# A change to a kernel

A Trainium2 kernel in raw Bass. Each change is traced through the code before it is run; then its result is given, and at the end why.

## The inputs

From the reference program:

~~~python
kernel_name = 'mk_xattn_seq_d4_seqx_r8_c7eb1f'
~~~

The reference program's inputs, by name, type and shape:

~~~text
x: float32 [4, 256, 256]
ctx_2048: float32 [4, 256, 256]
mask_BxS2_ik0: int32 [4, 256]
mask_1x1xSxS2_fc1: float32 [1, 1, 256, 256]
mask_Bx1xSxS2_ff1: float32 [4, 1, 256, 256]
mask_Bx1xSxS2_ff0: float32 [4, 1, 256, 256]
L0_xattn_q_w: float32 [256, 256]
L0_xattn_q_b: float32 [256]
L0_xattn_kv_w: float32 [256, 512]
L0_xattn_kv_b: float32 [512]
L0_xattn_out_w: float32 [256, 256]
L0_xattn_out_b: float32 [256]
L0_xattn_postnorm_w: float32 [256]
L0_xattn_mlp_w1: float32 [256, 1024]
L0_xattn_mlp_b1: float32 [1024]
L0_xattn_mlp_w2: float32 [1024, 256]
L0_xattn_mlp_b2: float32 [256]
L1_xattn_ln1_scale: float32 [256]
L1_xattn_ln1_offset: float32 [256]
L1_xattn_wq1: float32 [256, 2048]
L1_xattn_bq1: float32 [2048]
L1_xattn_wk1: float32 [256, 2048]
L1_xattn_bk1: float32 [2048]
L1_xattn_wv1: float32 [256, 2048]
L1_xattn_bv1: float32 [2048]
L1_xattn_wo1: float32 [2048, 256]
L1_xattn_bo1: float32 [256]
L1_xattn_bias_k1: float32 [1, 1, 16, 128]
L1_xattn_bias_v1: float32 [1, 1, 16, 128]
L1_xattn_ln2_scale: float32 [256]
L1_xattn_ln2_offset: float32 [256]
L1_xattn_wq2: float32 [256, 2048]
L1_xattn_bq2: float32 [2048]
L1_xattn_wk2: float32 [256, 2048]
L1_xattn_bk2: float32 [2048]
L1_xattn_wv2: float32 [256, 2048]
L1_xattn_bv2: float32 [2048]
L1_xattn_wo2: float32 [2048, 256]
L1_xattn_bo2: float32 [256]
L1_xattn_bias_k2: float32 [1, 1, 16, 128]
L1_xattn_bias_v2: float32 [1, 1, 16, 128]
L1_xattn_ln_mlp_scale: float32 [256]
L1_xattn_ln_mlp_offset: float32 [256]
L1_xattn_w_fc1: float32 [256, 1024]
L1_xattn_b_fc1: float32 [1024]
L1_xattn_w_fc2: float32 [1024, 256]
L1_xattn_b_fc2: float32 [256]
L2_xattn_ln1_s: float32 [256]
L2_xattn_ln1_b: float32 [256]
L2_xattn_w_qkv: float32 [256, 768]
L2_xattn_b_qkv: float32 [768]
L2_xattn_w_ao: float32 [256, 256]
L2_xattn_b_ao: float32 [256]
L2_xattn_ln2_s: float32 [256]
L2_xattn_ln2_b: float32 [256]
L2_xattn_w_q: float32 [256, 256]
L2_xattn_b_q: float32 [256]
L2_xattn_w_kv: float32 [256, 512]
L2_xattn_b_kv: float32 [512]
L2_xattn_w_co: float32 [256, 256]
L2_xattn_b_co: float32 [256]
L2_xattn_ln3_s: float32 [256]
L2_xattn_ln3_b: float32 [256]
L2_xattn_w1: float32 [256, 1024]
L2_xattn_b1: float32 [1024]
L2_xattn_w2: float32 [1024, 256]
L2_xattn_b2: float32 [256]
L3_xattn_Wq: float32 [256, 256]
L3_xattn_bq: float32 [256]
L3_xattn_Wk: float32 [256, 64]
L3_xattn_bk: float32 [64]
L3_xattn_Wv: float32 [256, 64]
L3_xattn_bv: float32 [64]
L3_xattn_Wo: float32 [256, 256]
L3_xattn_bo: float32 [256]
L3_xattn_gamma: float32 [256]
L3_xattn_beta: float32 [256]
~~~

## The kernel

This version passes the check below. Parts that the changes do not touch are left out, as marked.

~~~python
from contextlib import ExitStack
import concourse.bass as bass
from concourse import mybir
ALU = mybir.AluOpType
ACT = mybir.ActivationFunctionType
AX = mybir.AxisListType
F32 = mybir.dt.float32
I32 = mybir.dt.int32
P = 128
B = 4
T = 256
D = 256
KT = D // P
QT = T // P
F = 4 * D
FT = F // P
QUAD = 4
PROBS = 8
TURNED = 12
BIG = -1.0e30
# ... lines 21 to 26 stand in the diff
KQ_BANK, T_BANK, PV_BANK, V_BANK, Y_BANK = 2, 4, 6, 7, [3, 5]
K1 = T + 1
COLS = ["q0", "k0", "b10", "post", "ln1s", "ln1o", "ln2s", "ln2o", "lnms", "lnmo", "b11",
        "l2s1", "l2b1", "q2", "k2", "l2s2", "l2b2", "q2c", "k2c", "l2s3", "l2b3", "b12", "q3", "k3",
        "bq1", "bk1", "key1", "bq2", "bk2", "key2"]
WIDTHS = dict.fromkeys(COLS, KT) | dict.fromkeys(["b10", "b11", "b12"], FT) | {"k3": 1} | dict.fromkeys(
    ["bq1", "bk1", "key1", "bq2", "bk2", "key2"], G1 * H1)
ROWS = ["v0", "o0", "m0", "o1", "o2", "m1", "v2", "o2s", "v2c", "o2c", "m2", "v3", "o3", "gamma", "beta"]
COL_AT = {n: sum(WIDTHS[m] for m in COLS[:i]) for i, n in enumerate(COLS)}
# ... lines 36 to 42 stand in the diff
        return self.at(name, turn, max(k, 0))
class Part:
    def __init__(self, name, b, vrow, orow, w, self_kv, before, norm):
        self.name, self.b, self.vrow, self.orow, self.w, self.self_kv = name, b, vrow, orow, w, self_kv
# ... lines 47 to 57 stand in the diff
        self.vqs = 2 * self.tile_vqs
        self.units = QUAD * self.vqs
        self.count = len(parts) * self.units
        self.tiles = 2 * len(parts)
        self.ktiles = 2 if res == 2 else 1
        self.vw = 256 if res == 2 else 64
        self.uses = self._bank_uses()
    def unit(self, u):
        p, n = divmod(u, self.units)
        i, n = divmod(n, QUAD * self.tile_vqs)
        half, n = divmod(n, QUAD * self.res)
        return p, i, half, n // QUAD, n % QUAD
    def pv_slot(self, vq):
        return QUAD * vq + 10
    def tile_slot(self, tile):
        return self.pv_slot((tile + 1) * self.tile_vqs - 1)
    def y_slot(self, p):
        return self.tile_slot(2 * p + 1) + 4
# ... lines 76 to 89 stand in the diff
        return got + [p for p, x in enumerate(self.parts) if x.norm != "l3" and self.norm_slot(p) == slot]
    def _bank_uses(self):
        out = [(n, 0) for n in self.loads()]
        for slot in range(self.last_slot() + 1):
            out += [("n", p) for p in self.normed(slot)]
            out += [("y", p) for p in range(len(self.parts)) if self.y_slot(p) == slot]
            out += self.projected(slot)
        return out
    def use(self, what, p):
        return self.uses.index((what, p))
    def proj(self, what, p):
        return sum(w != "n" for w, _ in self.uses[:self.use(what, p) + 1])
    def bank_of(self, m):
        return [7, 6, 4, 5, 7][m] if m < len(self.loads()) else 7
    def before(self, m):
        same = [x for x in range(m) if self.bank_of(x) == self.bank_of(m)]
        return self.uses[same[-1]] if same else None
    def evacuated(self, what, p):
        by_scalar = what[0] == "k"
# ... lines 109 to 125 stand in the diff
    l1m=("ln", 1e-5, "lnms", "lnmo", "s"), l21=("ln", 1e-5, "l2s1", "l2b1", "s"),
    l22=("ln", 1e-5, "l2s2", "l2b2", "s"), l23=("ln", 1e-5, "l2s3", "l2b3", "s"), l3t=("raw", 0.0, None, None, "s"),
    l3=("last", 1e-6, None, None, None))
ADDED = [("a0", 0), ("a0", 1), ("a0", 2), ("m0", 0), ("a0", 3), ("m0", 1), ("m0", 2), ("m0", 3)] + [
    (n, b) for n in ("b11", "b12", "m1", "a2") for b in range(B)] + [
    ("a2c", b) for b in range(B)] + [("m2", b) for b in range(B)] + [("a3", b) for b in range(B)]
def build(nc, a):
    ctx = ExitStack()
    with ctx:
# ... lines 135 to 137 left out
        def sem(name):
            if name not in sems:
                sems[name] = ctx.enter_context(nc.semaphore(name))
            return sems[name]
# ... lines 142 to 145 left out
        hT = sb("hT", [P, B, KT, T])
        ctxT = sb("ctxT", [P, B, KT, T])
# ... lines 148 to 152 left out
        w_qkv = [sb(f"w_qkv{i}", [P, 3, KT, D]) for i in range(2)]
        w_o = [sb(f"w_o{i}", [P, 2, D]) for i in range(2)]
        w_m1 = sb("w_m1", [P, KT, F])
        w_m2 = sb("w_m2", [P, FT, D])
        g_qkv = [sb("g_qkv", [P, 3, KT, H1 * P])]
# ... lines 158 to 178 left out
        n = 3 * KT * H1 * P
        g_qkv.append(flat[:, 0:n].rearrange("p (w k d) -> p w k d", w=3, k=KT))
# ... lines 181 to 198 left out
        def row(name):
            return rows[:, ROWS.index(name), :]
        def row2(name):
            return rows[:, ROWS.index(name):ROWS.index(name) + 1, :].to_broadcast([P, QT, D])
        def both(b):
            return slice(b * QT, (b + 1) * QT)
        base = {}
# ... lines 206 to 212 stand in the diff
            uses = [w for w, _ in c.uses if w != "n"]
            return stage(1, dict(
                a_maskin0=0 if c.name == "0" else 32, a_maskin1=0 if c.name == "0" else 32, a_mask=5 if c.name == "2" else B,
                a_proj=len(uses), a_kout=sum(w[0] == "k" for w in uses), a_pout=sum(w[0] != "k" for w in uses), a_scores=units,
                a_masked=units if c.kinds == "mult" else 0, a_max=units, a_exp=units, a_t=units,
                a_tout=units - copies, a_toutv=copies, a_pv=units // QUAD, a_inv=tiles, a_recip=tiles, a_rt=tiles,
                a_rout=tiles, a_oout=tiles, a_yout=len(c.parts)))
# ... lines 220 to 225 left out
        def mlp_stage():
            return stage(B, dict(m_h=FT, m_gelu=FT, m_y=1, m_out=1))
        def wide_stage():
            return stage(1, dict(b_kqp=HEADS, b_kq=HEADS, b_vp=2 * UNITS, b_v=2 * UNITS, b_scores=2 * HEADS, b_rmax=HEADS,
                                 b_negmax=HEADS, b_exp=HEADS, b_recip=HEADS, b_probs=HEADS, b_t=HEADS, b_tout=HEADS,
                                 b_pv=HEADS, b_oout=HEADS, b_yh=HEADS, b_yout=UNITS, c_key=G1, c_keyout=G1,
# ... lines 232 to 234 left out
        S["a0"] = small_stage(SMALL[0])
        S["m0"] = mlp_stage()
        S["b11"] = wide_stage()
        S["b12"] = wide_stage()
        S["m1"] = mlp_stage()
        S["a2"] = small_stage(SMALL[1])
        S["m2"] = mlp_stage()
# ... lines 242 to 252 stand in the diff
        block = ctx.enter_context(nc.Block())
        @block.sync
# ... lines 255 to 262 stand in the diff
            load(marks[2][:, :], a["marks2"], "s_first")
            load(marks[4][:, :], a["marks4"], "s_first")
            load(ctxT[:, 0, :, :], a["ctxT"][0], "s_ctx")
            load(mask_i[:, :, :].rearrange("p b t -> p (b t)"), a["mask"].to_broadcast([P, B * T]), "s_mask")
            load(rows[:, 0:2, :].rearrange("p r d -> p (r d)"), a["rows"][:, 0:2 * D].to_broadcast([P, 2 * D]), "s_const")
            load(ident[:, :], a["ident"], "s_const")
            load(w_o[0][:, :, :], a["wo_0"], "s_const")
            load(x_rows[:, :, :], a["x"], "s_const")
# ... lines 271 to 276 stand in the diff
            def group_weights(j, g):
                bs, side = S[f"b1{j}"], g % 2
                before, n = (bs, g - 1) if g >= 2 else (S["b11"], G1 - 1 + g) if j == 2 else (None, 0)
                if before:
                    sp.wait_ge(sem("b_kqp"), before.at("b_kqp", 0, n * HEADS // G1))
                    sp.wait_ge(sem("b_vp"), before.at("b_vp", 0, n * 2 * B))
                load(g_qkv[side][:, :, :, :], a[f"g{j}"][g], f"c_qkv{side}")
                if before:
                    sp.wait_ge(sem("b_v"), before.at("b_v", 0, n * 2 * B))
                load(g_bv[:, side, :], a[f"gbv{j}"][g].to_broadcast([P, H1 * P]), f"c_bv{side}")
                if before:
                    sp.wait_ge(sem("b_yh"), before.at("b_yh", 0, n * HEADS // G1))
                    sp.wait_ge(sem("c_key"), before.at("c_key", 0, n))
                load(g_o[side][:, :, :], a[f"go{j}"][g], f"c_o{side}")
                load(g_key_v[:, side, :, :], a[f"gkey{j}"][g], f"c_o{side}")
            def mask_load(st, what, b, count):
                side = (b + 1) % 2
                sp.wait_ge(sem("a_max"), count)
# ... lines 295 to 297 left out
            sp.wait_ge(sem("a_scores"), end("a0", "a_scores"))
            group_weights(1, 1)
            sp.wait_ge(sem("m_y"), end("m0", "m_y", B))
# ... lines 301 to 303 left out
            sp.wait_ge(sem("a_yout"), end("a0", "a_yout"))
# ... lines 305 to 307 left out
            a2, a3, n2, n3 = S["a2"], S["a3"], SMALL[1].units, SMALL[2].units
# ... lines 309 to 311 left out
            sp.wait_ge(sem("m_y"), end("m1", "m_y", B))
            mlp_weights(2)
            mask_load(a2, "2c", 1, a2.at("a_max", 0, 4 * n2))
            sp.wait_ge(sem("a_yout"), a2.at("a_yout", 0, 4))
# ... lines 316 to 323 left out
            for b in range(B):
                sp.wait_ge(sem("l_out"), S["l3"].at("l_out", 0, b + 1))
                sp.dma_start(a["out"][b], z[:, both(b), :]).then_inc(sem("l_store"), 16)
            sp.wait_ge(sem("l_store"), end("l3", "l_store"))
        @block.tensor
        def _(pe):
            mm = nc.tensor.matmul
            def turn_rows(name, b, out):
                if NORMS[name][0] == "raw":
                    pe.wait_ge(sem("m_out"), S["m2"].at("m_out", b, 1))
# ... lines 334 to 336 left out
                for q in range(QT):
                    for k in range(KT):
# ... lines 339 to 341 left out
            def attention(c):
                st = S["a" + c.name]
                def keys(p, k, t):
                    x = c.parts[p]
                    src = hT if x.self_kv or t >= QT else ctxT
                    return src[:, x.b, k, t % QT * P:(t % QT + 1) * P]
                def free(use):
                    was = c.before(use)
                    if was and was[0] == "n":
                        name, b = (c.host, B - 1) if was[1] < 0 else (c.parts[was[1]].norm, c.parts[was[1]].b)
                        rows_turned(pe, name, b)
                    elif was:
                        name, count = c.evacuated(*was)
                        pe.wait_ge(sem(name), st.at(name, 0, count))
                def project(what, p, n):
                    x = c.parts[p]
# ... lines 358 to 360 left out
                    if n == 0:
                        free(m)
# ... lines 363 to 368 left out
                    if what == "q":
                        for k in range(KT):
                            last = mm(out[:, n * T:(n + 1) * T], w[:, 0, k, n * P:(n + 1) * P],
                                      hT[:, b, k, :], start=(k == 0), stop=(k == KT - 1))
                    elif what[0] == "k":
                        if c.name == "0" and b == 0:
                            pe.wait_ge(sem("s_ctx"), 16)
                        i = int(what[1]) if c.kv == 4 else n
                        src = [ctxT, hT][n] if c.kv == 4 else hT if x.self_kv else ctxT
                        if i < c.ktiles:
                            for k in range(KT):
                                last = mm(out[:, n * T:(n + 1) * T], w[:, 1, k, i * P:(i + 1) * P],
                                          src[:, b, k, :], start=(k == 0), stop=(k == KT - 1))
                            if i == c.ktiles - 1 and c.kv != 4:
                                last.then_inc(sem("a_proj"), 1)
                    else:
                        for k in range(KT):
                            last = mm(out[:, n * T:n * T + c.vw], keys(p, k, 2 * int(what[1]) + n),
                                      w[:, 2, k, 0:c.vw], start=(k == 0), stop=(k == KT - 1))
                    if n == 1 and (what[0] != "k" or c.kv == 4):
                        last.then_inc(sem("a_proj"), 1)
# ... lines 390 to 398 stand in the diff
                            out = bank[u % QUAD][:, part * T:(part + 1) * T] if c.halves == 1 else bank[u % QUAD][:, :]
                            last = mm(out, q_res[at, p % 2, i * c.res + r, q * P:(q + 1) * P],
                                      kT[at, p % 2, i % c.ktiles, 0:c.kv * P], start=True, stop=True)
                            if part == QT // c.halves - 1:
                                last.then_inc(sem("a_scores"), 1)
                def transposes(u):
                    pe.wait_ge(sem("a_exp"), st.at("a_exp", 0, u + 1))
                    if u >= 2:
                        name, count = c.copied(u - 2)
                        pe.wait_ge(sem(name), st.at(name, 0, count))
                    out = bank[4 + u % 2]
                    for n in range(4):
                        t, q = (n, 0) if c.kv == 4 else (n // 2, n % 2)
# ... lines 412 to 414 left out
                def times_v(vq):
                    for u in range(QUAD * vq, QUAD * (vq + 1)):
                        name, count = c.copied(u)
                        if u == QUAD * vq + 3 or c.by_vector(u) != c.by_vector(u + 1):
                            pe.wait_ge(sem(name), st.at(name, 0, count))
                    tile, first = divmod(vq, c.tile_vqs)
                    if vq % c.vqs == 0:
                        pe.wait_ge(sem("a_pout"), st.at("a_pout", 0, c.evacuated(c.loads()[-1], vq // c.vqs)[1]))
                    if first == 0 and tile > 0:
                        pe.wait_ge(sem("a_oout"), st.at("a_oout", 0, tile))
                    for t in range(c.kv):
                        for u in range(QUAD * vq, QUAD * (vq + 1)):
                            p, i, half, r, j = c.unit(u)
                            if c.res == 2:
# ... lines 429 to 431 left out
                            n = 2 * T // c.kv
                            last = mm(bank[6][SLOT * j:SLOT * (j + 1), half * P:half * P + n], v,
                                      pT[:, u % TURNED, t * n:(t + 1) * n], start=(r == 0 and t == 0),
                                      stop=(r == c.res - 1 and t == c.kv - 1), skip_group_check=True)
# ... lines 436 to 442 left out
                def outputs(p, q):
                    if q == 0:
                        free(c.use("y", p))
                        pe.wait_ge(sem("a_oout"), st.at("a_oout", 0, 2 * p + 2))
                    wo = w_o[c.parts[p].w]
                    for i in range(KT):
                        last = mm(bank[7][:, q * D:(q + 1) * D], oT[:, p % 2, i, q * P:(q + 1) * P], wo[:, i, :],
                                  start=(i == 0), stop=(i == KT - 1))
# ... lines 451 to 457 stand in the diff
                            pe.wait_ge(sem("a_pout"), st.at("a_pout", 0, c.evacuated("q", p)[1]))
                        scores(s)
                    if s == c.turn_lag:
                        pe.wait_ge(sem("a_pout"), st.at("a_pout", 0, c.evacuated(c.loads()[-1], 0)[1]))
                        if c.name == "0":
                            pe.wait_ge(sem("s_const"), 64)
                    for p in c.normed(s):
                        free(c.use("n", p))
                        name, b = (c.host, B - 1) if p < 0 else (c.parts[p].norm, c.parts[p].b)
                        turn_rows(name, b, bank[7])
                    for vq in range(c.count // QUAD):
                        if c.pv_slot(vq) == s:
                            times_v(vq)
                    if 0 <= s - c.turn_lag < c.count:
                        transposes(s - c.turn_lag)
# ... lines 473 to 475 left out
                    for p in range(len(c.parts)):
                        for q in range(QT):
                            if c.y_slot(p) + q == s:
                                outputs(p, q)
                    for n in range(2):
                        for what, p in c.projected(s - n) if s >= n else []:
                            project(what, p, n)
                for what in c.loads():
# ... lines 484 to 486 left out
            def mlp(n, before, own, after=None, c=None):
                st = S[f"m{n}"]
                pe.wait_ge(sem("s_wm"), 32 * (n + 1))
                for b in range(B):
                    for f in range(FT + 2):
                        if b == 0 and after:
                            for s in {1: [2, 3], 2: [4, 5, 6], 4: [7, 8, 9, 10, 11],
                                      8: range(12, c.last_slot() - c.count + 1)}.get(f, []):
                                after(c.count + s)
# ... lines 496 to 503 left out
                        if f < FT:
                            if f == 0:
                                rows_turned(pe, before, b)
                            pe.wait_ge(sem("m_gelu"), st.since("m_gelu", b, f - 3))
                            if b == 0 and f == 2 and n == 1:
                                pe.wait_ge(sem("b_yout"), end("b12", "b_yout"))
                            if b == 0 and f == 0 and n != 1:
                                pe.wait_ge(sem("a_max"), end("a" + c.name, "a_max"))
                            for k in range(KT):
                                last = mm(bank[f % 4][:, 0:T], w_m1[:, k, f * P:(f + 1) * P],
                                          hT[:, b, k, :], start=(k == 0), stop=(k == KT - 1))
                            last.then_inc(sem("m_h"), 1)
                        if f >= 2:
                            if f == 2:
                                pe.wait_ge(sem("m_out"), st.at("m_out", b))
# ... lines 519 to 521 left out
                            pe.wait_ge(sem("m_gelu"), st.at("m_gelu", b, f - 1))
# ... lines 523 to 525 left out
                    last.then_inc(sem("m_y"), 1)
            def wide(j, before, own):
                st = S[f"b1{j}"]
                def weights(name, g, count):
                    pe.wait_ge(sem(f"{name}{g % 2}"), st.at(f"{name}{g % 2}", 0, count * (g // 2 + 1)))
                def kq(n):
# ... lines 532 to 538 left out
                    pe.wait_ge(sem("b_kq"), st.at("b_kq", 0, n))
                    for k in range(KT):
                        mm(out[:, 0:T], g_qkv[g % 2][:, 1, k, h * P:(h + 1) * P], ctxT[:, b, k, :],
                           start=(k == 0), stop=(k == KT - 1))
                    for k in range(KT):
                        last = mm(out[:, T:2 * T], g_qkv[g % 2][:, 0, k, h * P:(h + 1) * P], hT[:, b, k, :],
                                  start=(k == 0), stop=(k == KT - 1))
                    last.then_inc(sem("b_kqp"), 1)
                def values(u, t):
# ... lines 548 to 550 left out
                    pe.wait_ge(sem("b_v"), st.at("b_v", 0, 2 * u + t))
                    for k in range(KT):
                        last = mm(bank[V_BANK][:, :], ctxT[:, b, k, t * P:(t + 1) * P], g_qkv[g % 2][:, 2, k, :],
                                  start=(k == 0), stop=(k == KT - 1))
                    last.then_inc(sem("b_vp"), 1)
                def scores(n):
                    pe.wait_ge(sem("b_kq"), st.at("b_kq", 0, n + 1))
                    pe.wait_ge(sem("b_exp"), st.at("b_exp", 0, n))
# ... lines 559 to 561 left out
                def transposes(n):
                    pe.wait_ge(sem("b_probs"), st.at("b_probs", 0, n + 1))
                    pe.wait_ge(sem("b_tout"), st.at("b_tout", 0, n))
# ... lines 565 to 569 left out
                def times_v(n):
                    u, h = divmod(n, H1)
                    if h == 0:
                        pe.wait_ge(sem("b_v"), st.at("b_v", 0, 2 * u + 2))
                    pe.wait_ge(sem("b_tout"), st.at("b_tout", 0, n + 1))
                    pe.wait_ge(sem("b_oout"), st.at("b_oout", 0, n))
# ... lines 576 to 579 left out
                def project(n):
# ... lines 581 to 584 left out
                    if h == 0:
                        pe.wait_ge(sem("b_yout"), st.at("b_yout", 0, u))
                    pe.wait_ge(sem("b_oout"), st.at("b_oout", 0, n + 1))
# ... lines 588 to 598 left out
                def learned_values(g):
                    pe.wait_ge(sem("b_v"), st.at("b_v", 0, 2 * min(4 * g + 3, 13)))
# ... lines 601 to 612 left out
                if j == 1:
                    pe.wait_ge(sem("m_gelu"), end("m0", "m_gelu", B))
# ... lines 615 to 622 left out
                if j == 1:
                    pe.wait_ge(sem("m_out"), end("m0", "m_out", B))
                for n in range(HEADS):
# ... lines 626 to 629 left out
                    if n == 0:
                        pe.wait_ge(sem("b_v"), st.at("b_v", 0, 2))
# ... lines 632 to 634 left out
                    if h == 0 and u in (2, 6, 10, 12):
                        learned_values([2, 6, 10, 12].index(u))
                    if h == 0 and u > UNITS - B:
                        b = u - (UNITS - B) - 1
                        if u == UNITS - B + 1:
                            pe.wait_ge(sem("b_v"), st.at("b_v", 0, 2 * u + 2))
# ... lines 641 to 644 left out
                    if h in (1, 2) and u + 1 < UNITS:
                        if h == 1 and u == 0:
                            rows_turned(pe, before, B - 1)
                        if h == 1 and u in (2, 6, 10, 12):
                            pe.wait_ge(sem("c_keyout"), st.at("c_keyout", 0, [2, 6, 10, 12].index(u) + 1))
# ... lines 650 to 654 left out
                    if h == H1 - 1 and u > UNITS - B:
                        if u + 1 < UNITS:
                            pe.wait_ge(sem("b_v"), st.at("b_v", 0, 2 * u + 4))
# ... lines 658 to 666 left out
            for s in range(c.count + 2):
                slot(s)
            mlp(0, "l0", "l11", slot, c)
# ... lines 670 to 672 left out
            mlp(1, "l1m", "l21")
            pe.wait_ge(sem("s_w1"), 32)
            rows_turned(pe, "l21", B - 2)
            pe.wait_ge(sem("m_gelu"), end("m1", "m_gelu", B))
            pe.wait_ge(sem("m_out"), end("m1", "m_out", B))
            c = SMALL[1]
            slot = attention(c)
            for s in range(c.count + 2):
                slot(s)
            mlp(2, "l23", "l3t", slot, c)
            pe.wait_ge(sem("s_w1"), 64)
            rows_turned(pe, "l3t", B - 2)
            pe.wait_ge(sem("m_gelu"), end("m2", "m_gelu", B))
            pe.wait_ge(sem("m_out"), end("m2", "m_out", B))
# ... lines 687 to 691 left out
        def _(act):
            def take_rows(name, b, src):
                kind, eps, scale, offset, by = NORMS[name]
                act.wait_ge(sem("l_t"), S[name].at("l_t", 0, b + 1))
                for k in range(KT):
                    last = nc.scalar.activation(hT[:, b, k, :], src[:, k * T:(k + 1) * T], ACT.Identity,
                                                bias=col(offset, k) if offset else 0.0,
                                                scale=col(scale, k) if scale else 1.0)
                last.then_inc(sem("l_hs"), 1)
            def attention(c):
                st = S["a" + c.name]
                def keys(what, p):
                    m = c.use(what, p)
                    act.wait_ge(sem("a_proj"), st.at("a_proj", 0, c.proj(what, p)))
                    if p >= 2:
                        act.wait_ge(sem("a_scores"), st.at("a_scores", 0, (p - 1) * c.units))
                    src, bias = bank[c.bank_of(m)], c.parts[p].kcol
                    if c.kv == 4:
                        i = int(what[1])
                        last = nc.scalar.activation(kT[:, p % 2, i, :], src[:, :], ACT.Identity, bias=col(bias, i))
                    else:
                        for i in range(c.ktiles):
                            last = nc.scalar.activation(kT[:, p % 2, i, 0:T], src[:, i * T:(i + 1) * T], ACT.Identity,
                                                        bias=col(bias, i))
                    last.then_inc(sem("a_kout"), 1)
                def exps(u):
# ... lines 718 to 720 left out
                    if tile >= 2 and u % (c.units // 2) == 0:
                        act.wait_ge(sem("a_recip"), st.at("a_recip", 0, tile - 1))
                    for q in ([half] if c.halves == 2 else range(QT)):
                        s = probs[:, u % PROBS, :] if c.halves == 2 else probs[:, u % PROBS, q * T:(q + 1) * T]
                        k = 0 if c.halves == 2 else q
                        last = nc.scalar.activation(s, s, ACT.Exp, bias=negmax[:, u % PROBS, k:k + 1], scale=-1.0,
                                                    accum_out=sums[:, tile % 2, q, j * c.res + r:j * c.res + r + 1])
                    last.then_inc(sem("a_exp"), 1)
                def turned(u):
                    act.wait_ge(sem("a_t"), st.at("a_t", 0, u + 1))
                    if u >= TURNED:
                        act.wait_ge(sem("a_pv"), st.at("a_pv", 0, (u - TURNED) // QUAD + 1))
                    nc.scalar.activation(pT[:, u % TURNED, :], bank[4 + u % 2][:, :], ACT.Copy).then_inc(sem("a_tout"), 1)
                for what in c.loads():
                    if what[0] == "k":
                        keys(what, 0)
                for slot in range(c.count + c.copy_lag):
                    if slot >= c.copy_lag and not c.by_vector(slot - c.copy_lag):
                        turned(slot - c.copy_lag)
                    if slot < c.count:
                        exps(slot)
                    ahead = slot - 1 + c.turn_lag - c.copy_lag
                    for p in [p for x in range(ahead if slot else 0, ahead + 1) for p in c.normed(x)]:
# ... lines 744 to 753 stand in the diff
                    act.wait_ge(sem("m_y"), st.at("m_y", b))
                    for f in range(FT):
                        act.wait_ge(sem("m_h"), st.at("m_h", b, f + 1))
                        nc.scalar.activation(h1T[:, f, :], bank[f % 4][:, 0:T], gelu,
                                             bias=col(f"b1{n}", f)).then_inc(sem("m_gelu"), 1)
                        if b >= 1 and f == NORM_AT + 1:
                            take_rows(own, b - 1, bank[7])
                    if b == 0 and NORMS[before][4] == "s":
                        take_rows(before, B - 1, bank[7])
            def wide(j, before, own):
                st = S[f"b1{j}"]
                scale = P ** -0.5
                def kq(n):
# ... lines 767 to 774 left out
                    nc.scalar.activation(qT1[:, n % 2, :], src[:, T:2 * T], ACT.Identity, bias=col(f"bq{j}", at))\
                        .then_inc(sem("b_kq"), 1)
                def exps(n):
# ... lines 778 to 780 left out
                    for q in range(QT):
                        last = nc.scalar.activation(probs1[:, n % 2, q, :], bank[q][:, 0:K1], ACT.Exp,
                                                    bias=stats1[:, n % 2, 1, q:q + 1], scale=scale,
                                                    accum_out=stats1[:, n % 2, 2, q:q + 1])
                    last.then_inc(sem("b_exp"), 1)
                def turned(n):
# ... lines 787 to 789 left out
                    nc.scalar.activation(pT1[:, n % 2, :, :].rearrange("p t q -> p (t q)"), bank[T_BANK][:, :],
                                         ACT.Copy).then_inc(sem("b_tout"), 1)
# ... lines 792 to 813 left out
            mlp(0, ACT.Gelu_apprx_tanh, "l0", "l11")
            wide(1, "l11", "l12")
            wide(2, "l12", "l1m")
            mlp(1, ACT.Gelu, "l1m", "l21")
            attention(SMALL[1])
            mlp(2, ACT.Gelu_apprx_tanh, "l23", "l3t")
            attention(SMALL[2])
        def plain_wait(dve):
            dve.sem_inc(sem("e_step"), 1)
        @block.vector
        def _(dve):
            v = nc.vector
            def row_stats(name, b, src):
# ... lines 827 to 839 left out
                if kind == "rms":
                    v.tensor_tensor(ms[:, at], mv[:, at, 0], mv[:, at, 0], ALU.mult).then_inc(sem("l_ms"), 1)
                    dve.wait_ge(sem("l_ms"), st.at("l_ms", 0, b + 1))
                    v.scalar_tensor_tensor(ms[:, at], ms[:, at], eps, mv[:, at, 1], ALU.add, ALU.add)\
                        .then_inc(sem("l_eps"), 1)
                else:
                    v.tensor_scalar(ms[:, at], mv[:, at, 1], eps, None, ALU.add).then_inc(sem("l_eps"), 1)
            def norm_rows(name, b, src):
# ... lines 848 to 851 left out
                if kind == "last":
                    for q in range(b * QT, (b + 1) * QT):
                        last = v.scalar_tensor_tensor(z[:, q, :], src[:, q, :], mv[:, q, 0:1], row("gamma"),
                                                      ALU.subtract, ALU.mult)
# ... lines 856 to 859 left out
                for q in range(b * QT, (b + 1) * QT):
                    if kind == "rms":
                        last = v.tensor_scalar(z[:, q, :], src[:, q, :], rstd[:, q:q + 1], None, ALU.mult)
                    elif kind == "ln":
                        last = v.tensor_scalar(z[:, q, :], src[:, q, :], mv[:, q, 0:1], rstd[:, q:q + 1],
                                               ALU.subtract, ALU.mult)
                    else:
                        last = v.scalar_tensor_tensor(z[:, q, :], z[:, q, :], rstd[:, q:q + 1], row("beta"),
                                                      ALU.mult, ALU.add)
                last.then_inc(sem("l_out" if kind == "last" else "l_z"), 1)
            def take_rows(name, b, src):
                kind, eps, scale, offset, by = NORMS[name]
                dve.wait_ge(sem("l_t"), S[name].at("l_t", 0, b + 1))
                for k in range(KT):
                    last = v.tensor_scalar(hT[:, b, k, :], src[:, k * T:(k + 1) * T], col(scale, k), None, ALU.mult)
                last.then_inc(sem("l_hv"), 1)
            def attention(c):
                st = S["a" + c.name]
                dst = y_rows if c.name == "0" else x_rows
                def queries(p):
                    m, b = c.use("q", p), c.parts[p].b
                    dve.wait_ge(sem("a_proj"), st.at("a_proj", 0, c.proj("q", p)))
                    if p >= 2:
                        dve.wait_ge(sem("a_scores"), st.at("a_scores", 0, (p - 1) * c.units))
                    src = bank[c.bank_of(m)]
                    for i in range(KT):
                        for r in range(c.res):
                            last = v.tensor_scalar(q_res[:, p % 2, i * c.res + r, :], src[:, i * T:(i + 1) * T],
                                                   col(c.parts[p].qcol, i), marks[c.res][:, r:r + 1], ALU.add, ALU.mult)
                    last.then_inc(sem("a_pout"), 1)
                def values(what, p):
                    m = c.use(what, p)
                    dve.wait_ge(sem("a_proj"), st.at("a_proj", 0, c.proj(what, p)))
# ... lines 893 to 896 left out
                    to = v_two if c.res == 2 else v_four
                    src = bank[c.bank_of(m)][:, :].rearrange("p (t w) -> p t w", t=2)[:, :, 0:c.vw]
                    src = src.rearrange("p t (s r d) -> p t s r d", s=n, r=c.res)
                    add = row(c.parts[p].vrow)[:, 0:c.vw].rearrange("p (s r d) -> p s r d", s=n, r=c.res)
                    for r in range(c.res):
                        for x in range(2):
                            out = to[:, p % 2, t + x, r, :].rearrange("p (s r d) -> p s r d", s=n, r=c.res)
                            last = v.tensor_tensor(out[:, :, r, :], src[:, x, :, r, :], add[:, :, r, :], ALU.add)
                    last.then_inc(sem("a_pout"), 1)
                def mask_side(p):
                    x = c.parts[p]
# ... lines 908 to 910 left out
                def times_mask(u):
                    p = c.unit(u)[0]
                    if u % c.units == 0:
                        dve.wait_ge(sem("a_mask"), st.at("a_mask", 0, mask_count(p)))
                    dve.wait_ge(sem("a_scores"), st.at("a_scores", 0, u + 1))
                    if u >= PROBS:
                        dve.wait_ge(sem("a_t"), st.at("a_t", 0, u - PROBS + 1))
                    v.tensor_tensor(probs[:, u % PROBS, :], bank[u % QUAD][:, :],
                                    mask_m[:, mask_side(p), :], ALU.mult).then_inc(sem("a_masked"), 1)
                def maxima(u):
                    p = c.unit(u)[0]
                    if c.kinds == "mult":
                        dve.wait_ge(sem("a_masked"), st.at("a_masked", 0, u + 1))
                    else:
                        if u % c.units == 0:
# ... lines 926 to 930 left out
                    src = out if c.kinds == "mult" else bank[u % QUAD][:, :]
                    n = 2 * T // (3 - c.halves)
                    for q in range(3 - c.halves):
                        at = slice(q * n, (q + 1) * n)
                        last = v.tensor_tensor_reduce(out[:, at], src[:, at], mask_a[:, mask_side(p), at], -c.scale, HIGHEST,
                                                      ALU.add, ALU.min, negmax[:, u % PROBS, q:q + 1])
                    last.then_inc(sem("a_max"), 1)
                def turned(u):
                    dve.wait_ge(sem("a_t"), st.at("a_t", 0, u + 1))
                    if u >= TURNED:
                        dve.wait_ge(sem("a_pv"), st.at("a_pv", 0, (u - TURNED) // QUAD + 1))
                    v.tensor_copy(pT[:, u % TURNED, :], bank[4 + u % 2][:, :]).then_inc(sem("a_toutv"), 1)
                def invert(tile):
                    n = 4 * c.res
                    dve.wait_ge(sem("a_exp"), st.at("a_exp", 0, (tile + 1) * c.units // 2))
# ... lines 946 to 954 left out
                def outputs(tile):
# ... lines 956 to 958 left out
                        dve.wait_ge(sem("a_proj"), st.at("a_proj", 0, c.proj("y", tile // 2 - 2)))
                    dve.wait_ge(sem("a_rout"), st.at("a_rout", 0, tile + 1))
                    v.tensor_tensor(oT[:, tile // 2 % 2, tile % 2, :], bank[6][:, 0:T], recipT[:, :], ALU.mult)\
                        .then_inc(sem("a_oout"), 1)
                def add_outputs(p):
                    x = c.parts[p]
                    added(dve, "a" + x.name, x.b)
                    dve.wait_ge(sem("a_proj"), st.at("a_proj", 0, c.proj("y", p)))
                    yb = dst[:, both(x.b), :]
                    v.tensor_tensor(yb, bank[7][:, :].rearrange("p (q d) -> p q d", q=QT), yb, ALU.add)\
                        .then_inc(sem("a_yout"), 1)
                    dve.wait_ge(sem("a_yout"), st.at("a_yout", 0, p + 1))
                    dve.sem_inc(sem("a_pout"), 1)
                    row_stats(x.norm, x.b, dst)
                queries(0)
                if c.host:
                    norm_rows(c.host, B - 1, x_rows)
                if c.name == "0":
                    dve.wait_ge(sem("s_const"), 64)
                for what in c.loads():
# ... lines 979 to 1001 stand in the diff
                    for s in range(max(slot - 4, 0), slot + 1):
                        for what, p in c.projected(s):
                            if c.after(s + 1) == slot and what == "q":
                                queries(p)
                            elif c.after(s + 1) == slot and what[0] == "v":
                                values(what, p)
            def mlp(n, before, own):
# ... lines 1009 to 1011 left out
                for b in range(B):
# ... lines 1013 to 1015 left out
                    dve.wait_ge(sem("m_y"), st.at("m_y", b, 1))
                    for q in range(QT):
                        xq = x_rows[:, b * QT + q, :]
                        last = v.tensor_tensor(xq, bank[4 + q][:, 0:D], xq, ALU.add)
                    last.then_inc(sem("m_out"), 1)
                    if NORMS[own][0] != "raw":
                        dve.wait_ge(sem("m_out"), st.at("m_out", b, 1))
                        row_stats(own, b, x_rows)
            def wide(j, before, own):
                st = S[f"b1{j}"]
                scale = P ** -0.5
                def values(u, t):
# ... lines 1028 to 1034 left out
                    v.tensor_tensor(v1[:, u % 2, t, :], src[:, :], g_bv[:, g % 2, :], ALU.add).then_inc(sem("b_v"), 1)
                def maxima(n):
# ... lines 1037 to 1041 left out
                    v.tensor_scalar(stats1[:, n % 2, 1, :], stats1[:, n % 2, 0, :], -scale, None,
                                    ALU.mult).then_inc(sem("b_negmax"), 1)
                def normalise(n):
                    u, h = divmod(n, H1)
                    g, b = divmod(u, B)
                    dve.wait_ge(sem("b_exp"), st.at("b_exp", 0, n + 1))
                    v.reciprocal(stats1[:, n % 2, 3, :], stats1[:, n % 2, 2, :]).then_inc(sem("b_recip"), 1)
                    dve.wait_ge(sem("b_recip"), st.at("b_recip", 0, n + 1))
                    for q in range(QT):
                        at = probs1[:, n % 2, q, :]
                        last = v.tensor_scalar(at, at, stats1[:, n % 2, 3, q:q + 1], None, ALU.mult)
# ... lines 1053 to 1057 left out
                def outputs(n):
# ... lines 1059 to 1061 left out
                    v.tensor_copy(oT1[:, n % H1, :], bank[PV_BANK][:, 0:T]).then_inc(sem("b_oout"), 1)
                def add_outputs(u):
# ... lines 1064 to 1067 left out
                    for q in range(QT):
                        xq = x_rows[:, b * QT + q, :]
                        last = v.tensor_tensor(xq, bank[Y_BANK[q]][:, 0:D], xq, ALU.add)
                    last.then_inc(sem("b_yout"), 1)
                    if g == G1 - 1:
                        dve.wait_ge(sem("b_yout"), st.at("b_yout", 0, u + 1))
                        row_stats(own, b, x_rows)
                def learned_values(g):
# ... lines 1076 to 1080 left out
                    v.tensor_tensor(key_out[:, :], bank[V_BANK][0:G1 * H1, 0:D], key_out[:, :],
                                    ALU.add).then_inc(sem("c_keyout"), 1)
# ... lines 1083 to 1088 left out
                for n in range(HEADS):
# ... lines 1090 to 1096 left out
                    if h == 0 and u in (2, 6, 10, 12):
                        learned_values([2, 6, 10, 12].index(u))
# ... lines 1099 to 1107 left out
            mlp(0, "l0", "l11")
            wide(1, "l11", "l12")
            wide(2, "l12", "l1m")
            mlp(1, "l1m", "l21")
            attention(SMALL[1])
            mlp(2, "l23", "l3t")
# ... lines 1114 to 1116 left out
        def _(pool):
# ... lines 1118 to 1121 left out
            def first_mask(b):
                if b >= 2:
                    pool.wait_ge(sem("a_max"), S["a0"].at("a_max", 0, (b - 1) * SMALL[0].units))
                nc.gpsimd.tensor_scalar(mask_a[:, b % 2, 0:T], mask_i[:, b, :], 0.0, BIG, ALU.is_equal, ALU.mult)\
                    .then_inc(sem("a_mask"), 1)
            def additive(c, what, b):
# ... lines 1128 to 1133 left out
                if c.kinds == "mult":
                    ins = nc.gpsimd.tensor_scalar(to, of, -1.0, 10000.0 / c.scale, ALU.add, ALU.mult)
                else:
                    ins = nc.gpsimd.tensor_scalar(to, of, 1.0 / c.scale, 0.0, ALU.mult, ALU.add)
                ins.then_inc(sem("a_mask"), 1)
            def bias(orow, b, dst=x_rows):
                nc.gpsimd.tensor_tensor(dst[:, both(b), :], x_rows[:, both(b), :], row2(orow),
                                        ALU.add).then_inc(sem("r_add"), 1)
# ... lines 1142 to 1153 left out
            bias("o0", 0, y_rows)
            bias("o0", 1, y_rows)
            first_mask(2)
            bias("o0", 2, y_rows)
            pool.wait_ge(sem("s_rows"), 16)
            power("l0", 0)
            bias("m0", 0)
            first_mask(3)
            bias("o0", 3, y_rows)
            for b in range(1, B):
                power("l0", b)
# ... lines 1165 to 1172 left out
            for b in range(B):
                power_and_bias("l21", b, "o2s")
# ... lines 1175 to 1184 left out
            for b in range(B):
# ... lines 1186 to 1188 left out
                pool.wait_ge(sem("l_t"), S["l3t"].at("l_t", 0, b + 1))
# ... lines 1190 to 1195 left out
def _layouts(i):
# ... lines 1197 to 1238 left out
    for j in (1, 2):
# ... lines 1240 to 1243 left out
        kv = np.zeros((G1, P, H1, heads), np.float32)
# ... lines 1245 to 1275 left out
~~~

## The check

Each version is built for the chip and then run in the instruction-level simulator with its race detector on. The run must end, and the outputs must be finite and agree with the reference within bounds. A version can fail by a data race, a semaphore race, a deadlock, NaN or inf, wrong values, a read of memory that it has not written, or a refusal by the build. The simulator fills memory that was never written with NaN and refuses most reads of bytes that still belong to an earlier tile.

## Change 1, to the kernel above

~~~diff
--- before.py
+++ after.py
@@ -21,6 +21,7 @@
 HIGHEST = 3.0e38
 SLOT = 32
 NORM_AT = 5
+STARTED = ["m_gelu", "m_out", "m_y", "b_kq", "b_v", "b_exp", "b_tout", "b_oout", "b_yout"]
 G1, H1 = 4, 4
 UNITS = G1 * B
 HEADS = UNITS * H1
@@ -36,7 +37,7 @@
 NCOL = sum(WIDTHS.values())
 class Tally:
     def __init__(self, base, per):
-        self.base, self.per = {n: base.get(n, 1) for n in per}, per
+        self.base, self.per = {n: base.get(n, int(n in STARTED)) for n in per}, per
     def at(self, name, turn, k=0):
         return turn * self.per[name] + (self.base[name] + k)
     def since(self, name, turn, k):
@@ -47,11 +48,10 @@
         self.before, self.norm = before, norm
         self.qcol, self.kcol = "q" + name, "k" + name
 class Small:
-    def __init__(self, name, parts, kv=KT, res=2, kinds="mult", scale=1.0, group=4, turn_lag=4, copy_lag=4,
+    def __init__(self, name, parts, kv=KT, res=2, kinds="mult", scale=1.0, turn_lag=4, copy_lag=4,
                  vector_copies=(), host=None):
         self.name, self.parts, self.kv, self.res, self.kinds, self.scale = name, parts, kv, res, kinds, scale
-        self.vector_copies, self.group, self.turn_lag, self.copy_lag = vector_copies, group, turn_lag, copy_lag
-        self.host = host
+        self.vector_copies, self.turn_lag, self.copy_lag, self.host = vector_copies, turn_lag, copy_lag, host
         self.dh = SLOT // res
         self.halves = 2 if kv == 4 else 1
         self.tile_vqs = res * self.halves
@@ -76,14 +76,16 @@
     def norm_slot(self, p):
         return self.y_slot(p) + 6
     def after(self, slot):
-        return slot | (self.group - 1)
+        return slot - 1 if self.kinds == "mult" else slot | (QUAD - 1)
+    def invert_slot(self, tile):
+        return (tile + 1) * self.units // 2 + (1 if self.kinds == "mult" else 3)
     def last_slot(self):
-        return self.after(self.norm_slot(len(self.parts) - 1))
+        return self.norm_slot(len(self.parts) - 1) | (QUAD - 1)
     def loads(self):
         return ["q"] + [f"k{i}" for i in range(2 if self.kv == 4 else 1)] + [f"v{i}" for i in range(self.kv // 2)]
     def projected(self, slot):
         p, s = divmod(slot, self.units)
-        at = [2, 6, 14] if len(self.loads()) == 3 else [2, 6, 14, 22, 26]
+        at = [3, 6, 13] if self.kinds == "mult" else [2, 6, 14] if len(self.loads()) == 3 else [2, 6, 14, 22, 26]
         return [(n, p + 1) for n, x in zip(self.loads(), at) if x == s and p + 1 < len(self.parts)]
     def normed(self, slot):
         got = [-1] if slot == 0 and self.host else []
@@ -109,17 +111,18 @@
         mine = sum(w != "n" and (w[0] == "k") == by_scalar for w, _ in self.uses[:self.use(what, p) + 1])
         return ("a_kout" if by_scalar else "a_pout"), mine
     def by_vector(self, u):
-        return u % QUAD in self.vector_copies
+        return u % 8 in self.vector_copies
     def copied(self, u):
         mine = sum(self.by_vector(x) == self.by_vector(u) for x in range(u + 1))
         return ("a_toutv" if self.by_vector(u) else "a_tout"), mine
 SMALL = [
-    Small("0", [Part("0", b, "v0", "o0", 0, False, None, "l0") for b in range(B)], kv=4, kinds="add", scale=1.0 / 16),
+    Small("0", [Part("0", b, "v0", "o0", 0, False, None, "l0") for b in range(B)], kv=4, kinds="add", scale=1.0 / 16,
+          vector_copies=(0, 4)),
     Small("2", [Part("2", b, "v2", "o2s", 1, True, "l21", "l22") for b in range(B)]
           + [Part("2c", b, "v2c", "o2c", 0, False, "l22", "l23") for b in range(B)],
-          scale=0.25, group=2, turn_lag=5, copy_lag=3, host="l21"),
+          scale=0.25, turn_lag=5, copy_lag=3, host="l21"),
     Small("3", [Part("3", b, "v3", "o3", 1, False, "l3t", "l3") for b in range(B)], res=4, kinds="add",
-          scale=8.0 ** -0.5, vector_copies=(0,), host="l3t"),
+          scale=8.0 ** -0.5, vector_copies=(0, 3, 6), host="l3t"),
 ]
 NORMS = dict(
     l0=("rms", 1e-6, "post", None, "v"), l11=("ln", 1e-5, "ln1s", "ln1o", "s"), l12=("ln", 1e-5, "ln2s", "ln2o", "s"),
@@ -206,7 +209,7 @@
         def stage(turns, per):
             t = Tally(base, per)
             for n, v in per.items():
-                base[n] = base.get(n, 1) + turns * v
+                base[n] = base.get(n, int(n in STARTED)) + turns * v
             return t
         def small_stage(c):
             units, tiles, copies = c.count, c.tiles, sum(c.by_vector(u) for u in range(c.count))
@@ -242,11 +245,10 @@
         S["a3"] = small_stage(SMALL[2])
         for name in NORMS:
             S[name] = norm_stage(name)
-        base["r_add"] = 1 + len(ADDED)
         def end(st, name, turns=1):
             return S[st].base[name] + turns * S[st].per[name]
         def added(eng, st, b):
-            eng.wait_ge(sem("r_add"), 1 + ADDED.index((st, b)) + 1)
+            eng.wait_ge(sem("r_add"), ADDED.index((st, b)) + 1)
         def rows_turned(eng, name, b):
             s = "l_h" + NORMS[name][4]
             eng.wait_ge(sem(s), S[name].at(s, 0, b + 1))
@@ -255,8 +257,6 @@
         def _(sp):
             def load(dst, src, name):
                 sp.dma_start(dst, src).then_inc(sem(name), 16)
-            for name in sorted(base):
-                sp.sem_inc(sem(name), 1)
             load(w_qkv[0][:, :, :, :], a["w_0"], "s_first")
             load(hT[:, 0, :, :], a["xT"][0], "s_first")
             load(cols[:, :], a["cols"], "s_first")
@@ -271,6 +271,8 @@
             load(hT[:, 1:B, :, :], a["xT"][1:B].rearrange("b p k t -> p b k t"), "s_rest")
             load(ctxT[:, 1:B, :, :], a["ctxT"][1:B].rearrange("b p k t -> p b k t"), "s_rest")
             load(rows[:, 2:, :].rearrange("p r d -> p (r d)"), a["rows"][:, 2 * D:].to_broadcast([P, (len(ROWS) - 2) * D]), "s_rows")
+            for name in STARTED:
+                sp.sem_inc(sem(name), 1)
             def mlp_weights(n):
                 load(w_m1[:, :, :], a[f"w1_{n}"], "s_wm")
                 load(w_m2[:, :, :], a[f"w2_{n}"], "s_wm")
@@ -390,9 +392,9 @@
                 def scores(first):
                     free = "a_masked" if c.kinds == "mult" else "a_max"
                     if first >= QUAD:
-                        pe.wait_ge(sem(free), st.at(free, 0, first + c.group - QUAD))
+                        pe.wait_ge(sem(free), st.at(free, 0, first))
                     for part in range(QT // c.halves):
-                        for u in range(first, first + c.group):
+                        for u in range(first, first + QUAD):
                             p, i, half, r, j = c.unit(u)
                             at = slice(SLOT * j, SLOT * (j + 1))
                             q = half if c.halves == 2 else part
@@ -451,7 +453,7 @@
                     if q == 1:
                         last.then_inc(sem("a_proj"), 1)
                 def slot(s):
-                    if s < c.count and s % c.group == 0:
+                    if s < c.count and s % QUAD == 0:
                         if s % c.units == 0:
                             p, n = s // c.units, [w for w in c.loads() if w[0] == "k"][-1]
                             pe.wait_ge(sem("a_kout"), st.at("a_kout", 0, c.evacuated(n, p)[1]))
@@ -744,10 +746,9 @@
                         name, b = (c.host, B - 1) if p < 0 else (c.parts[p].norm, c.parts[p].b)
                         if NORMS[name][4] == "s":
                             take_rows(name, b, bank[7])
-                    if slot >= 1:
-                        for what, p in c.projected(slot - 1):
-                            if what[0] == "k":
-                                keys(what, p)
+                    for what, p in c.projected(ahead) if ahead >= 0 else []:
+                        if what[0] == "k":
+                            keys(what, p)
             def mlp(n, gelu, before, own):
                 st = S[f"m{n}"]
                 for b in range(B):
@@ -979,23 +980,25 @@
                     if what[0] == "v":
                         values(what, 0)
                 if c.kinds == "mult":
-                    times_mask(0)
+                    for u in range(QUAD):
+                        times_mask(u)
                 for slot in range(c.last_slot() + 1):
                     if slot < c.count:
-                        if c.kinds == "mult" and slot + 1 < c.count:
-                            times_mask(slot + 1)
                         maxima(slot)
+                        if c.kinds == "mult" and slot % QUAD == 3 and slot + 1 < c.count:
+                            for u in range(slot + 1, slot + 1 + QUAD):
+                                times_mask(u)
                     if 0 <= slot - c.copy_lag < c.count and c.by_vector(slot - c.copy_lag):
                         turned(slot - c.copy_lag)
                     for tile in range(c.tiles):
-                        if (tile + 1) * c.units // 2 + 3 == slot:
+                        if c.invert_slot(tile) == slot:
                             invert(tile)
                         if c.after(c.tile_slot(tile)) == slot:
                             outputs(tile)
                     for p, x in enumerate(c.parts):
                         if c.after(c.y_slot(p) + 1) == slot:
                             add_outputs(p)
-                        if c.y_slot(p) + 5 == slot:
+                        if c.after(c.y_slot(p) + 1) + 2 == slot:
                             norm_rows(x.norm, x.b, dst)
                         if c.after(c.norm_slot(p)) == slot and NORMS[x.norm][4] == "v":
                             take_rows(x.norm, x.b, bank[7])
~~~

### Trace

1. Hunks in diff order.
 - `STARTED` and `Tally`/`stage`: nine semaphores keep base 1, all others get base 0.
 - `group` is removed; `after`, `invert_slot`, `last_slot` and `projected` change the slots of stage "2" (`kinds="mult"`).
 - `by_vector` becomes modulo 8; "0" copies u%4==0 on DVE, "3" copies u%8 in {0,3,6}. This touches `pT`, banks 4/5, `a_tout` and `a_toutv`.
 - `r_add` loses its base. SP's increments move after the loads and cover only `STARTED`.
 - `scores` always issues four units (banks 0..3).
 - ACT `keys` follow `ahead`.
 - DVE: `times_mask` runs in fours, and `invert`, `outputs` and `norm_rows` move.

2. Semaphore bases. Does any wait now expect the removed +1? `Tally` and `stage` use the same `int(n in STARTED)`, and `end` reads `base`. `added` becomes `ADDED.index(...) + 1`; Pool's first `bias` gives 1, matching index 0. `l_store`, `a_maskin0/1` and the `c_` names come out of the same tallies at base 0, and SP no longer adds to them. Counts agree.

3. Does SP's late +1 on the nine create a wait that two increments can meet? `m_gelu`: PE's first wait is `since(...)`=1 before any `m_h`, so ACT's increment follows SP's. `m_y`: ACT waits 1 before its gelus, which PE's `m_y` needs. `m_out`: PE waits `st.at("m_out", b)`=1 before the `m_y` that DVE needs. `b_kq`, `b_v`, `b_exp`, `b_tout`, `b_oout` and `b_yout` each have a PE wait with count 0 (`kq`, `values`, `scores`, `transposes`, `times_v`, `project`) ahead of the first producer's increment. SP has no wait before the nine `sem_inc`.

4. Geometry of "2": units=16, count=128, tile_vqs=2, 16 tiles. `pv_slot`=4vq+10, `tile_slot`=8t+14, `y_slot`=16p+26, `norm_slot`=16p+32, `last_slot`=144|3=147. PE covers slots 0..129, then `mlp` covers 130..147 through s=2..19; DVE runs 0..147. The ranges match.

5. Score banks. PE at slot 4 waits `a_masked` ≥ 4, then writes banks 0..3. DVE issues `times_mask(0..3)` before the loop, waiting `a_scores` 1..4, which slot 0 gives. At DVE slot 3, `maxima(3)` then `times_mask(4..7)` wait `a_scores` 5..8 from PE slot 4, already permitted by masked=4. Last: DVE slot 123 masks 124..127 and slot 127 stops on `slot + 1 < c.count`. No bank is overwritten before its masked read ends.

6. `probs` reuse and a possible cycle: at DVE slot s≡3 mod 4, `times_mask(s+4)` needs `a_t` ≥ s-3, that is `transposes(s-4)` at PE slot s+1. Does that PE slot need later DVE work? Its `scores(s+1)` needs masked s+1, done. For s=15, slot 16 also needs part 1's q (DVE slot 3) and k (ACT slot 5). For s=31, slot 32's `turn_rows` needs part 0's z: `norm_rows` runs at DVE slot `after(27)+2`=28, and the v before it in bank 7 is emptied at DVE slot 29. `a_exp` 28 needs `a_max` 28, given. `copied(25)` is ACT slot 28. No cycle. The `a_t` wait also orders the `probs` and `negmax` overwrite after `exps(u-8)`.

7. Bank 7 in "2". In a 16-slot block PE uses n at 0, q at 3/4, k at 6/7, y at 10/11, v at 13/14. With `after(x)=x-1`, DVE takes q at slot 3, y at 10, v at 13; each waits for the PE slot one later. PE slot 4 needs masked 4, already done, and slots 11 and 14 contain no scores. `a_pout` order is q, y, v, the order of `uses`, so `evacuated` names the right count. The next use always starts at least two slots later and waits through `free`. For n, ACT `take_rows` at slot 31 (`ahead`=32) precedes PE's q at 35.

8. ACT keys. In "2" `ahead`=slot+1, so ACT slot 5 handles k of PE slots 6/7. PE slot 7 needs `transposes(2)`: `a_exp` 3 and `a_tout` 1, both issued earlier by ACT. The same ACT slot already needed `a_t` 3 from PE slot 7 for `turned(2)`. In "0" and "3" `ahead`=slot-1, the old timing. `kT` reuse keeps the `a_scores` wait.

9. Tiles. `invert_slot`=8t+9 waits `a_exp` 8t+8; ACT slot 8t+7 first does `turned(8t+4)`, PE slot 8t+9, whose `scores(8t+8)` needs masked 8t+8, done at DVE slot 8t+7. `outputs` at 8t+13 waits for PE slot 8t+14's values: `copied(8t+7)` is ACT slot 8t+10, and `scores(8t+12)` has masked 8t+12 from DVE slot 8t+11. `times_v` of the next tile at PE slot 8t+18 waits `a_oout` t+1. Last: `outputs(15)` at 133, PE slot 134 inside `mlp` f=2, reached without a DVE item after 133. The bodies that issue `a_rt` and `a_rout` are left out; nothing is rested on them.

10. DVE copies in "0". `turned(u)` at DVE slot u+4 needs PE slot u+4. Could PE be waiting for DVE there? PE slot 48 needs z from `norm_rows` at `after(43)+2`=45 and k1 emptied by ACT. PE slot 42 needs `a_oout` 2 from DVE slot `after(38)`=39. `times_v` at 16t+10 needs `outputs(t-1)` at 16t+7. All earlier. Last, u=124 at DVE slot 128, inside the loop to 147.

11. Are the copy waits complete? For "3", units 0..7 go V,S,S,V,S,S,V,S. `times_v(0)` waits at u=0, 2, 3 and `times_v(1)` at 5, 6, 7; `copied` counts are cumulative per engine. `transposes(u)` waits `copied(u-2)` for bank 4+u%2, so PE never overwrites a bank under either reader. `pT` reuse waits `a_pv` in both copies. `a_toutv` per-stage totals use the same `by_vector`. PSUM to SBUF on VectorE is legal by the Trainium skill's page "PSUM — Partial Sum Buffer".

12. Earlier `norm_rows` (28 instead of 31 in the block) needs Pool's statistics. Does Pool wait for a later `a_max` first? In "0", `power("l0", 1)` follows `first_mask(3)`, `a_max` 64, while DVE is at slot 77: available. In "2" Pool's order is in left-out lines; part p would block only on an `a_max` above 16p+29 placed before it, and the printed lines show none.

13. The masks of "2c" use `a_max` 64 for part 5, needed at u=80, first asked at DVE slot 79. `a_max` 64 also means parts up to 3 finished with that mask side, as `maxima` follows `times_mask`. Closed.

14. Weighing: no printed line fails. The riskiest new access is `times_mask` four ahead into `probs`, closed by `dve.wait_ge(sem("a_t"), st.at("a_t", 0, u - PROBS + 1))` together with PE slot s+1 being reachable. What remains is Pool's unseen order in "2", which could only cause a deadlock. The forecast is a pass.

Verdict before the run: it passes the check (chance of passing: 82 in 100).

### Result

The version passed the check. It also gave the right result on a Trainium2 chip.

## Why change 1 passed

A near version failed with a semaphore race:

~~~text
SemaphoreRace: DVE (I-12926) waits for semaphore $112 a_proj >= 2, which can be met by SP (I-68) (incremented it to 1), PE (I-239) (incremented it to 2) and also by PE (I-239) (incremented it to 2), PE (I-245) (incremented it to 3), PE (I-251) (incremented it to 4): on hardware the wait may pass after either.
~~~

From that version to this one:

~~~diff
--- before.py
+++ after.py
@@ -22,4 +22,5 @@
 SLOT = 32
 NORM_AT = 5
+STARTED = ["m_gelu", "m_out", "m_y", "b_kq", "b_v", "b_exp", "b_tout", "b_oout", "b_yout"]
 G1, H1 = 4, 4
 UNITS = G1 * B
@@ -37,5 +38,5 @@
 class Tally:
     def __init__(self, base, per):
-        self.base, self.per = {n: base.get(n, 1) for n in per}, per
+        self.base, self.per = {n: base.get(n, int(n in STARTED)) for n in per}, per
     def at(self, name, turn, k=0):
         return turn * self.per[name] + (self.base[name] + k)
@@ -209,5 +210,5 @@
             t = Tally(base, per)
             for n, v in per.items():
-                base[n] = base.get(n, 1) + turns * v
+                base[n] = base.get(n, int(n in STARTED)) + turns * v
             return t
         def small_stage(c):
@@ -245,9 +246,8 @@
         for name in NORMS:
             S[name] = norm_stage(name)
-        base["r_add"] = 1 + len(ADDED)
         def end(st, name, turns=1):
             return S[st].base[name] + turns * S[st].per[name]
         def added(eng, st, b):
-            eng.wait_ge(sem("r_add"), 1 + ADDED.index((st, b)) + 1)
+            eng.wait_ge(sem("r_add"), ADDED.index((st, b)) + 1)
         def rows_turned(eng, name, b):
             s = "l_h" + NORMS[name][4]
@@ -264,6 +264,4 @@
             load(marks[4][:, :], a["marks4"], "s_first")
             load(ctxT[:, 0, :, :], a["ctxT"][0], "s_ctx")
-            for name in sorted(base):
-                sp.sem_inc(sem(name), 1)
             load(mask_i[:, :, :].rearrange("p b t -> p (b t)"), a["mask"].to_broadcast([P, B * T]), "s_mask")
             load(rows[:, 0:2, :].rearrange("p r d -> p (r d)"), a["rows"][:, 0:2 * D].to_broadcast([P, 2 * D]), "s_const")
@@ -274,4 +272,6 @@
             load(ctxT[:, 1:B, :, :], a["ctxT"][1:B].rearrange("b p k t -> p b k t"), "s_rest")
             load(rows[:, 2:, :].rearrange("p r d -> p (r d)"), a["rows"][:, 2 * D:].to_broadcast([P, (len(ROWS) - 2) * D]), "s_rows")
+            for name in STARTED:
+                sp.sem_inc(sem(name), 1)
             def mlp_weights(n):
                 load(w_m1[:, :, :], a[f"w1_{n}"], "s_wm")
~~~

The place most likely to break was the starting count of the semaphores. SP's increments now follow many loads, so engines may already be at work when they land.

The line that keeps it right is `base.get(n, int(n in STARTED))`, in `Tally` and `stage`, with `for name in STARTED:` in place of `for name in sorted(base):`. `a_proj` is not in `STARTED`: its base is 0, SP never touches it, and PE alone raises it.

The near version gave every name base 1 and let SP add it after the `ctxT` load. DVE's wait for `a_proj >= 2` could then be met by SP (I-68) plus PE (I-239), or by PE's increments alone, as the message says. In the kernel before the change SP's increments stood before the `s_first` loads; PE's wait on those is left out, but likely ordered them.

The nine names still given a late +1 are safe because a consumer first waits for that +1 before the producer can count. An example is `pe.wait_ge(sem("m_gelu"), st.since("m_gelu", b, f - 3))`, which is 1 at f=0, before any `m_h`.

The rule comes from the message: a wait must not be reachable by different sets of unordered increments.

The trace in hindsight. The forecast was right. Steps 2 and 3 decide it: the bases agree, and each of the nine late increments is waited for before its producer counts.

Step 9 is false twice. "masked 8t+8, done at DVE slot 8t+7": `times_mask` for 8t+4 to 8t+7 is issued at DVE slot 8t+3. "masked 8t+12 from DVE slot 8t+11": it is reached at 8t+7. Both counts come four slots earlier, so the conclusion stands.

Step 14 ranks `times_mask` riskiest; the near run shows a fault in the starting counts, which steps 2 and 3 had covered.

Step 2 on `l_store`, step 9 on `a_rt` and `a_rout`, step 12 on Pool's order and step 13 on mask sides rest partly on left-out lines. The pass settles Pool's order for the checker.

To carry over. When start-up increments of semaphores are moved behind other work, check for each name whether a consumer waits for that increment before any other engine can raise the same semaphore. If none does, and an increment that some wait does not count is ordered neither after that wait nor after the increments it counts, the name should start at 0 in every count derived from it.
